# A change to a kernel

A Trainium2 kernel in raw Bass. Each change is traced through the code before it is run; then its result is given, and at the end why.

## The inputs

The reference program's inputs, by name, type and shape:

~~~text
x: float32 [64, 64, 256]
ctx_2048: float32 [64, 64, 256]
mask_BxS2_ff1: float32 [64, 64]
g_xattn: float32 [2]
g_ffn: float32 [2]
L0_xattn_Wq: float32 [64, 64]
L0_xattn_bq: float32 [64]
L0_xattn_Wk: float32 [64, 64]
L0_xattn_bk: float32 [64]
L0_xattn_Wv: float32 [64, 64]
L0_xattn_bv: float32 [64]
L0_xattn_Wo: float32 [64, 64]
L0_xattn_bo: float32 [64]
L0_ffn_router_w: float32 [256, 8]
L0_ffn_gate_proj: float32 [8, 256, 128]
L0_ffn_up_proj: float32 [8, 256, 128]
L0_ffn_down_proj: float32 [8, 128, 256]
L1_xattn_Wq: float32 [256, 256]
L1_xattn_bq: float32 [256]
L1_xattn_Wk: float32 [256, 256]
L1_xattn_bk: float32 [256]
L1_xattn_Wv: float32 [256, 256]
L1_xattn_bv: float32 [256]
L1_xattn_Wqf: float32 [64, 16]
L1_xattn_Wkf: float32 [64, 16]
L1_xattn_Wo: float32 [256, 256]
L1_xattn_bo: float32 [256]
L1_ffn_ln_w: float32 [256]
L1_ffn_ff_ln_w: float32 [256]
L1_ffn_wq: float32 [256, 2048]
L1_ffn_wk: float32 [256, 512]
L1_ffn_wv: float32 [256, 512]
L1_ffn_wo: float32 [2048, 256]
L1_ffn_wg: float32 [256, 16]
L1_ffn_w1: float32 [16, 256, 256]
L1_ffn_w3: float32 [16, 256, 256]
L1_ffn_w2: float32 [16, 256, 256]
~~~

## The kernel

This version passes the check below. Parts that the changes do not touch are left out, as marked.

~~~python
from contextlib import ExitStack
import numpy as np
import concourse.bass as bass
from concourse import mybir
fp32 = mybir.dt.float32
fp32r = mybir.dt.float32r
ALU = mybir.AluOpType
ACT = mybir.ActivationFunctionType
AX = mybir.AxisListType.X
BATCH, SEQ, DIM = 64, 64, 256
ROWS = BATCH * SEQ
PART = 128
# ... lines 13 to 20 left out
        self.live = not isinstance(k, int) or 0 <= self.n < TILES
    def plus(self, d):
        return Tile(self.k, self.c + d)
def past(eng, sem, count):
    if not (isinstance(count, int) and count <= 0):
        eng.wait_ge(sem, count)
# ... lines 27 to 42 left out
class Router:
    def __init__(self, nc, st, name, stage, h, c, EXPERTS, TOP, norm, GRP, slot=None, wk=None, expert=None, rows=None):
        sb = lambda n, s, d=fp32: st.enter_context(nc.sbuf_tensor(f"{name}_r_{n}", s, d))
        sem = lambda n: nc.alloc_semaphore(f"{name}_r_{n}")
# ... lines 47 to 94 left out
    def prepare(self, dve):
        dve.wait_ge(self.zeroed, 4)
        dve.wait_ge(self.const_in, 16 * (6 if self.norm == "rms" else 5))
        for k in range(self.KC if self.norm == "rms" else 0):
            dve.tensor_scalar(self.router[:, k, :], self.router[:, k, :], self.norm_w[:, k:k + 1], None, ALU.mult
                              ).then_inc(self.router_ready, 1)
    def spread(self, dve, g, row):
# ... lines 102 to 111 left out
        else:
            dve.tensor_tensor(var[:], mv[:, :, 0], mv[:, :, 0], ALU.mult).then_inc(self.stat, self.stat_ticks.one())
# ... lines 114 to 121 left out
    def centre(self, dve, g):
        dve.wait_ge(self.rstd_ready, g + 1)
        past(dve, self.row_ready, self.GRP * g)
        dve.scalar_tensor_tensor(out=self.shift[:], in0=self.mv[:, :, 0], scalar=-1.0, in1=self.rstd[:],
                                 op0=ALU.mult, op1=ALU.mult).then_inc(self.shift_ready, 1)
    def scale(self, act, g, row):
# ... lines 128 to 131 left out
        for i in range(self.GRP):
# ... lines 133 to 136 left out
            else:
                act.activation(self.rows[:, t, :], row(t), ACT.Copy, scale=self.rstd[:, i:i + 1]).then_inc(self.row_ready, 1)
# ... lines 139 to 145 left out
    def keep_turned(self, act, n, src, ht):
        act.wait_ge(self.t_ready, n + 1)
        past(act, self.s_ready, n // self.pieces)
        act.activation(ht, src, ACT.Copy).then_inc(self.ht_ready, 1)
# ... lines 150 to 159 left out
    def keep_scores(self, act, g, tiles, src):
# ... lines 161 to 163 left out
        act.activation(self.score[:, g * tiles:(g + 1) * tiles, 0:self.EXPERTS],
                       src.rearrange("p (t e) -> p t e", t=tiles), ACT.Copy).then_inc(self.score_out, 1)
    def choose(self, dve, first, tiles, graded):
# ... lines 167 to 173 left out
        dve.tensor_tensor(self.weight[:, s, :], self.score[:, s, 0:E], top8[:, s, 0:1].to_broadcast([PART, tiles, E]), ALU.subtract
# ... lines 175 to 194 left out
    def keep_ranks(self, act, src):
        act.wait_ge(self.rank_ready, 1)
        act.activation(self.kept[:], src[:, 0:self.EXPERTS * (self.n + 1)], ACT.Copy).then_inc(self.rank_out, 1)
    def place(self, dve):
# ... lines 199 to 213 left out
        self.sums = run[now]
        dve.wait_ge(route, ticks.n)
        dve.tensor_tensor(self.base[:], run[now][:, pad:], self.blocks_of[:], ALU.subtract).then_inc(route, ticks.one())
        dve.tensor_scalar(self.ended[:], run[now][:, pad:], self.order[:], None, ALU.is_le).then_inc(route, ticks.one())
        dve.wait_ge(route, ticks.n)
        dve.tensor_scalar(self.base[:], self.base[:], float(PART), 1.0, ALU.mult, ALU.add).then_inc(route, ticks.one())
# ... lines 220 to 224 left out
        dve.tensor_tensor(self.key[:], self.key[:], self.picked[:], ALU.mult).then_inc(route, ticks.one())
# ... lines 226 to 230 left out
    def limits(self, dve, out, more, done):
        E = self.EXPERTS
        dve.wait_ge(self.route, self.ticks.n)
        dve.tensor_scalar_add(out, self.sums[0:1, self.pad + E - self.TOP:self.pad + E], float(more)).then_inc(done, 1)
# ... lines 235 to 237 left out
    def keep_map(self, act, src):
        act.wait_ge(self.map_ready, 1)
        act.activation(self.map_row[:], src[0:1, 0:self.blocks], ACT.Copy).then_inc(self.map_out, 1)
# ... lines 241 to 243 left out
    def weigh(self, dve):
        E, n, route, ticks, weight, wsum = self.EXPERTS, self.n, self.route, self.ticks, self.weight, self.wsum
        dve.wait_ge(self.exp_ready, 1)
        dve.tensor_tensor(weight[:], weight[:], self.picked[:], ALU.mult).then_inc(route, ticks.one())
# ... lines 248 to 250 left out
        dve.reciprocal(wsum[:], wsum[:]).then_inc(route, ticks.one())
        dve.wait_ge(route, ticks.n)
        dve.tensor_tensor(weight[:], weight[:], wsum[:].unsqueeze(2).to_broadcast([PART, n, E]), ALU.mult
# ... lines 254 to 256 left out
        for k in range(self.TOP):
# ... lines 258 to 260 left out
            dve.tensor_tensor(same, same, weight[:], ALU.mult).then_inc(route, ticks.one())
# ... lines 262 to 293 left out
def stage_softmax_attention(nc, x_in, x_out, ctx, c):
    HEADS, GROUPS, KC, T, HALF, PAIRS = 16, 4, 8, 256, 2, 8
# ... lines 296 to 299 left out
    sb = lambda n, s, d=fp32: st.enter_context(nc.sbuf_tensor("soft_" + n, s, d))
    sem = lambda n: nc.alloc_semaphore("soft_" + n)
    with st:
# ... lines 303 to 317 left out
        rep = sb("rep", [PART, 4, GROUPS, 2 * T], fp32r)
        top = sb("top", [PART, 2, HALF, PART], fp32r)
        peak = sb("peak", [PART, 2, T], fp32r)
        vaug = sb("vaug", [PART, 4, HALF, HEADS, 32])
        prob = sb("prob", [PART, 4, 2, 2 * T])
        o_raw = sb("o_raw", [PART, 2, GROUPS, T])
        packed, sums = sb("packed", [PART, 2, T]), sb("sums", [PART, 2, T])
        rsum, on = sb("rsum", [PART, T]), sb("on", [PART, 2, T])
        y, xo = sb("y", [PART, 2, T]), sb("xo", [PART, KEEP, T])
        turned = sb("turned", [PART, T])
        route = Router(nc, st, "soft", "moe0", 0, c, 8, 2, "layer", 1)
        ps = lambda n, w: st.enter_context(nc.psum_tensor("soft_" + n, [PART, w], fp32))
        p_a, p_b = ps("pa", 4 * T), ps("pb", 4 * T)
        p_o, p_x = ([ps(f"{n}{i}", 2 * T) for i in range(2)] for n in ("po", "px"))
        moe_rows = c["moe_rows"] = [nc.dram_tensor(f"moe_rows{h}", (n * CLEAR, DIM), fp32, kind="Internal").ap()
# ... lines 333 to 342 left out
        qk_ready, qkrot_ready, v_ready = sem("qk"), sem("qkrot"), sem("v")
        cos_done, sin_done, roped_ready = sem("cosd"), sem("sind"), sem("roped")
        hi_ready, lo_ready, vaug_ready = sem("hi"), sem("lo"), sem("vaug")
        rep_in, peak_in = [sem(f"rep{i}") for i in range(4)], [sem(f"peak{i}") for i in range(2)]
        a_ready, a_done, peak_ready = sem("a"), sem("a_done"), sem("peak_out")
        b_ready, prob_ready, pv_done, o_out = sem("b"), sem("prob"), sem("pv"), sem("o_out")
        pack_in = [sem(f"pack{i}") for i in range(2)]
        rsum_ready, on_ready, wo_ready = sem("rsum"), sem("on"), sem("wo")
        y_ready, xo_ready = sem("y"), sem("xo")
        stored = [sem(f"stored{i}") for i in range(KEEP)]
        cleared = [sem(f"cleared{i}") for i in range(2)]
        route.tables(nc)
        NCONST = 6
        REP, PACK = 16 * 12, 16 * 8
        live = lambda n: 0 <= n < TILES
# ... lines 358 to 362 left out
        with nc.Block() as block:
# ... lines 364 to 412 left out
            def _(pool):
# ... lines 414 to 423 left out
                for i in every:
                    t = i - 3
                    if live(t):
                        pool.wait_ge(y_ready, t + 1)
# ... lines 428 to 439 left out
                    if live(t):
                        pool.wait_ge(o_out, GROUPS * (t + 1))
                        past(pool, on_ready, t - 1)
                        for j in range(4):
                            to = slice(32 * j, 32 * j + 32)
                            for row, dst in ((0, packed), (KC, sums)):
                                pool.dma_start(dst[to, t % 2, :], o_raw[32 * j + row:32 * j + row + KC, t % 2, :, :]
                                               ).then_inc(pack_in[t % 2], 16)
                    n = i + 4
                    if live(n):
# ... lines 450 to 452 left out
                        past(pool, lo_ready, n)
                        pool.tensor_tensor(roped[:], by_cos[:], by_sin[:], ALU.add).then_inc(roped_ready, 1)
                        pool.wait_ge(hi_ready, n + 1)
                        pool.tensor_tensor(parts[:, n % 2, 0:4:2, :], roped[:].rearrange("p (n t) -> p n t", n=2),
                                           parts[:, n % 2, 1:4:2, :].bitcast(fp32), ALU.subtract).then_inc(lo_ready, 1)
                    if live(t):
                        pool.wait_ge(rsum_ready, t + 1)
                        past(pool, wo_ready, t - 1)
                        pool.tensor_tensor(on[:, t % 2, :], packed[:, t % 2, :], rsum[:], ALU.mult).then_inc(on_ready, 1)
                    if RANK + 1 < i < TILES:
                        if i == RANK + 2:
                            pool.wait_ge(cleared[0], 16 * CLEARS[0])
                        route.send(pool, SENDS * (i - RANK - 2), SENDS * (i - RANK - 1))
                route.send(pool, SENDS * (TILES - RANK - 2), 2 * ROUTED)
            @block.scalar
            def _(act):
# ... lines 469 to 479 left out
                def keep(t, g):
                    if live(t):
                        act.wait_ge(pv_done, GROUPS * t + g + 1)
                        if g == 0:
                            past(act, pack_in[t % 2], PACK * (t // 2))
                        act.activation(o_raw[:, t % 2, g, :], p_o[g % 2][:, 0:T], ACT.Copy).then_inc(o_out, 1)
                for i in every:
# ... lines 487 to 506 left out
                    if live(n):
                        past(act, peak_in[n % 2], 64 * (n // 2))
                        act.activation(peak[0:HEADS, n % 2, :], p_x[0][0:HEADS, T:2 * T], ACT.Copy).then_inc(peak_ready, 1)
                    n = i + 3
                    if live(n):
                        past(act, pv_done, GROUPS * (n - 3))
                        act.activation(vaug[:, n % 4, :, :, 0:KC].rearrange("p c h k -> p (c h) k"),
                                       p_x[0][:, 0:T].rearrange("p (n k) -> p n k", k=KC), ACT.Copy).then_inc(vaug_ready, 1)
# ... lines 515 to 527 left out
                    if live(n):
                        act.wait_ge(roped_ready, n + 1)
                        past(act, rep_in[n % 4 - 2], REP * ((n - 2) // 4 + 1) if n >= 2 else 0)
                        act.activation(parts[:, n % 2, 1:4:2, :], roped[:].rearrange("p (n t) -> p n t", n=2), ACT.Copy
                                       ).then_inc(hi_ready, 1)
                    t = i - 2
                    if live(t):
                        act.wait_ge(wo_ready, t + 1)
# ... lines 536 to 538 left out
                        act.activation(y[:, t % 2, :], p_x[1][:, 0:T], ACT.Identity, bias=shift[:], scale=gate[:]
                                       ).then_inc(y_ready, 1)
            @block.vector
            def _(dve):
# ... lines 543 to 548 left out
                dve.tensor_scalar(shift[:], p_x[0][:, 7:8], cols[:, 4:5], gate[:], ALU.add, ALU.mult
                                  ).then_inc(shift_ready, 1)
                def rope(n, rotated):
# ... lines 552 to 556 left out
                    for s in range(2):
                        b = 2 * s + int(rotated)
                        dve.scalar_tensor_tensor(out=out[:, s * T:(s + 1) * T], in0=p_x[1][:, s * T:(s + 1) * T],
                                                 scalar=cols[:, b:b + 1], in1=table[:, s * T:(s + 1) * T],
                                                 op0=ALU.add, op1=ALU.mult).then_inc(done, 1)
# ... lines 562 to 573 left out
                for i in every:
# ... lines 575 to 593 left out
                    if live(new):
                        dve.wait_ge(rstd_ready, new + 1)
                        dve.scalar_tensor_tensor(out=low[:], in0=mv[:, 0:1], scalar=-1.0, in1=rstd[:],
                                                 op0=ALU.mult, op1=ALU.mult).then_inc(low_ready, 1)
# ... lines 598 to 604 left out
                    if i == RANK - 1:
                        route.tally(dve)
                    if i == RANK + 1:
                        route.place(dve)
                    if i == RANK + 3:
                        route.weigh(dve)
                    t = i - 1
                    if live(t):
                        dve.wait_ge(pack_in[t % 2], PACK * (t // 2 + 1))
                        past(dve, on_ready, t)
                        dve.reciprocal(rsum[:], sums[:, t % 2, :]).then_inc(rsum_ready, 1)
            @block.tensor
            def _(pe):
                pe.wait_ge(const_in, 16 * NCONST)
                pe.matmul(p_x[0][:, 0:8], w_out[:], cols[:], start=True, stop=True).then_inc(bias_mm, 1)
                pe.wait_ge(ident_ready, 1)
                pe.wait_ge(shift_ready, 1)
# ... lines 622 to 648 left out
                def values(i, g):
                    if not live(i):
                        return
                    pe.wait_ge(prob_ready, 2 * (PAIRS * i + 2 * g + 2))
                    pe.wait_ge(vaug_ready, i + 1)
                    past(pe, o_out, GROUPS * i + g - 1)
                    for sc in range(HALF):
                        for j in range(4):
                            mm = pe.matmul(p_o[g % 2][32 * j:32 * j + 32, 0:T], vaug[:, i % 4, sc, 4 * g + j, :],
                                           prob[:, (2 * g + j // 2) % 4, j % 2, sc * T:(sc + 1) * T],
                                           start=(sc == 0), stop=(sc == HALF - 1), tile_position=(0, 32 * j))
                    mm.then_inc(pv_done, 1)
                def project(n, rotated):
# ... lines 662 to 666 left out
                    else:
# ... lines 668 to 670 left out
                        past(pe, y_ready, n - 6)
# ... lines 672 to 674 left out
                for i in every:
# ... lines 676 to 678 left out
                    values(i - 1, 3)
# ... lines 680 to 684 left out
                    values(i, 0)
# ... lines 686 to 708 left out
                    values(i, 1)
                    both(i, 6)
                    t = i - 2
                    if live(t):
                        pe.wait_ge(on_ready, t + 1)
                        past(pe, sin_done, 2 * min(i + 5, TILES))
                        past(pe, y_ready, t)
                        pe.matmul(p_x[1][:, 0:T], w_out[:], on[:, t % 2, :], start=True, stop=True).then_inc(wo_ready, 1)
# ... lines 717 to 726 left out
                    values(i, 2)
# ... lines 728 to 751 left out
    for r, at in enumerate(rows):
# ... lines 753 to 764 left out
def stage_experts(nc, name, x_in, x_out, w_gate, w_up, w_down, c, EXPERTS, HIDDEN, TOP, norm, skip=None):
# ... lines 766 to 786 left out
    sem = lambda n: nc.alloc_semaphore(f"{name}_{n}")
    xs_rows = c["moe_rows"]
    ys_rows = [nc.dram_tensor(f"{name}_ys_rows", (SLOTS[0], DIM), fp32, kind="Internal").ap(), c["moe_ys"][0:SLOTS[1], :]]
    with st:
        def sb(n, s, d=fp32, of=st):
            return of.enter_context(nc.sbuf_tensor(f"{name}_{n}", s, d))
# ... lines 793 to 797 left out
        at = sb("at", [PART, 2, MC, PART])
# ... lines 799 to 815 left out
        bank = lambda n: st.enter_context(nc.psum_tensor(f"{name}_{n}", [PART, CHUNK], fp32))
# ... lines 817 to 825 left out
        at_mm, at_ready, y_mm, y_ready = sem("at_mm"), sem("at"), sem("y_mm"), sem("y")
# ... lines 827 to 839 left out
        with nc.Block() as block:
# ... lines 841 to 899 left out
            def _(pool):
# ... lines 901 to 921 left out
                for k in reversed(range(TOP)):
                    stored_to = pool.value_load(until[0:1, TOP - 1 - k:TOP - k], min_val=START[1] + 4, max_val=ALL + 3)
                    pool.wait_ge(y_ready, stored_to)
# ... lines 925 to 932 left out
            def _(act):
# ... lines 934 to 941 left out
                def high(e):
                    act.wait_ge(raw_in[e % RAWS], 32 * (e // RAWS + 1))
                    if norm == "layer":
                        act.activation(w_hi[:, e, :, :], raw[:, e % RAWS, :, :], ACT.Copy).then_inc(whi_ready, KC)
                    else:
                        for k in range(KC):
                            act.activation(w_hi[:, e, k, :], raw[:, e % RAWS, k, :], ACT.Copy, scale=route.norm_w[:, k:k + 1]
# ... lines 949 to 965 left out
                for b in range(-2, ALL + 2):
                    if b + 2 < EXPERTS:
                        high(b + 2)
                    if b + 2 < ALL:
                        act.wait_ge(xt_mm, b + 3)
                        past(act, gu_mm, b + 1)
                        act.activation(xt_hi[:, b % 2, :, :], p_t[b % 2][:, 0:DIM].rearrange("p (k t) -> p k t", k=KC),
                                       ACT.Copy).then_inc(xhi_ready, 1)
# ... lines 974 to 978 left out
                    if 0 <= b < ALL:
                        act.wait_ge(at_mm, b + 1)
                        past(act, y_mm, b - 1)
                        act.activation(at[:, b % 2, :, :], p_at[b % 2][:, 0:HIDDEN].rearrange("p (m t) -> p m t", m=MC),
                                       ACT.Copy).then_inc(at_ready, 1)
                    routing(b)
                    if b >= 2:
                        n = b - 2
                        act.wait_ge(y_ready, n + 1)
# ... lines 988 to 991 left out
            def _(dve):
                sums = Ticks()
# ... lines 994 to 1003 left out
                def routing(b):
# ... lines 1005 to 1018 left out
                    if b == WEIGH:
                        route.weigh(dve)
                        if norm == "layer":
                            dve.wait_ge(route.wk_ready, TOP)
                            dve.tensor_scalar(wk[:], wk[:], gate[:], None, ALU.mult).then_inc(gated, 1)
                            dve.wait_ge(gated, 1)
                def combine(t):
# ... lines 1026 to 1028 left out
                    for k in range(TOP):
# ... lines 1030 to 1034 left out
                        else:
                            op.then_inc(added, sums.one())
                    if norm == "rms":
                        dve.wait_ge(added, sums.n)
                        dve.scalar_tensor_tensor(out=row, in0=row, scalar=gate[:], in1=sk[:, t % SUMS, :],
                                                 op0=ALU.mult, op1=ALU.add).then_inc(final, 1)
                dve.wait_ge(table_in, 48)
                dve.wait_ge(gate_ready, 1)
                for b in range(-2, ALL + 1):
                    if b + 2 < EXPERTS:
                        low(b + 2)
                    if b + 2 < ALL:
                        dve.wait_ge(xhi_ready, b + 3)
                        past(dve, gu_mm, b + 1)
                        dve.tensor_tensor(xt_lo[:, b % 2, :, :], p_t[b % 2][:, 0:DIM].rearrange("p (k t) -> p k t", k=KC),
                                          xt_hi[:, b % 2, :, :].bitcast(fp32), ALU.subtract).then_inc(xlo_ready, 1)
                    if 0 <= b + 1 < ALL:
                        dve.wait_ge(silu_ready, b + 2)
                        past(dve, at_mm, b)
                        dve.tensor_tensor(act_f[:, (b + 1) % 2, :], silu[:, (b + 1) % 2, :],
                                          p_gu[(b + 1) % 2][:, HIDDEN:W2], ALU.mult).then_inc(act_ready, 1)
                    if b >= 1:
# ... lines 1057 to 1059 left out
                        dve.tensor_copy(ys[:, n % 3, :], p_y[n % 2][:, 0:DIM]).then_inc(y_ready, 1)
# ... lines 1061 to 1064 left out
                for n in range(ALL - 3, ALL):
                    dve.wait_ge(ys_out[n % 3], 16 * (n // 3 + 1))
                    dve.memset(spare[0:1, 1 + n % 3:2 + n % 3], 0.0).then_inc(y_ready, 1)
# ... lines 1068 to 1167 left out
def stage_linear_attention(nc, x_in, x_out, ctx, c):
    KC, TPC, HEADS, HC, F = 2, CHUNK // PART, 16, 16, 64
    PAIRS, HALF = HEADS // 2, 4
    E = HC + 1
    WQ, WK, WV, WFQ, WFK, WEND = 0, 512, 1024, 1536, 2048, 2560
    st = ExitStack()
    sb = lambda n, s, d=fp32: st.enter_context(nc.sbuf_tensor(f"la_{n}", s, d))
    sem = lambda n: nc.alloc_semaphore(f"la_{n}")
    with st:
# ... lines 1177 to 1195 left out
        on, o_t = sb("on", [PART, 2, DIM]), sb("o_t", [PART, 2, DIM])
        xr, y, xo = sb("xr", [PART, 2, DIM]), sb("y", [PART, DIM]), sb("xo", [PART, 2, DIM])
        bank = lambda n: st.enter_context(nc.psum_tensor(f"la_{n}", [PART, CHUNK], fp32))
# ... lines 1199 to 1209 left out
        q_mm, den_ready, on_ready = sem("q_mm"), sem("den"), sem("on")
        ot_mm, ot_ready, y_mm, y_ready, xo_ready = sem("ot_mm"), sem("ot"), sem("y_mm"), sem("y"), sem("xo")
        held, next_in = sem("held"), sem("next")
        stored = [sem(f"stored{i}") for i in range(2)]
        def live(ch):
            return not isinstance(ch.k, int) or 0 <= ch.n < CHUNKS
# ... lines 1216 to 1229 left out
        with nc.Block() as block:
# ... lines 1231 to 1276 left out
            def _(act):
                act.wait_ge(const_in, 16 * 7)
                act.activation(w_hi[:], raw, ACT.Copy).then_inc(whi_ready, 1)
                act.activation(gate[:], cols[:, 4:5], ACT.Tanh).then_inc(gate_ready, 1)
                def chunk_step(ch):
                    new = ch.plus(1)
                    for t in range(TPC):
                        r = Row(ch, t - 1)
                        for half in range(2):
                            if r.live:
# ... lines 1287 to 1289 left out
                                act.activation(kv[0:F, r.slot, HALF * half:HALF * half + HALF, :, 0, :],
                                               p_kv[0:F, 0:HALF * 2 * E].rearrange("p (a b e) -> p a b e", a=HALF, b=2),
                                               ACT.Copy).then_inc(kv_low, 1)
# ... lines 1293 to 1305 left out
                        if r.live:
                            act.wait_ge(ot_mm, r.n + 1)
                            past(act, y_mm, r.n - 1)
                            act.activation(o_t[:, r.slot, :], p_y[:, 0:DIM], ACT.Copy).then_inc(ot_ready, 1)
                program(act, chunk_step)
            @block.vector
            def _(dve):
                dve.wait_ge(const_in, 16 * 7)
                dve.wait_ge(whi_ready, 1)
                dve.tensor_tensor(w_lo[:], raw, w_hi[:].bitcast(fp32), ALU.subtract).then_inc(wlo_ready, 1)
# ... lines 1316 to 1326 left out
                def normalise(ch):
                    dve.wait_ge(rstd_ready, ch.n + 1)
                    past(dve, t_ready, TPC * ch.n)
                    for t in range(TPC):
                        dve.tensor_scalar(hn[:, t, :], rows[:, ch.slot, 0, t, :], mv[:, t, 0:1], rstd[:, t:t + 1],
                                          ALU.subtract, ALU.mult).then_inc(hn_ready, 1)
                def chunk_step(ch):
                    new = ch.plus(1)
                    for t in range(TPC):
                        now, r1, r2, r4 = Row(ch, t), Row(ch, t - 1), Row(ch, t - 2), Row(ch, t - 4)
                        for half in range(2):
                            if now.live:
                                dve.wait_ge(kf_mm, 2 * now.n + half + 1)
                                past(dve, kv_mm, 2 * (now.n - 1))
                                dve.tensor_scalar(kf[:, now.slot, half * CHUNK:(half + 1) * CHUNK], p_k[:], 0.0,
                                                  mask[:, bass.ds(now.n, 1)], ALU.max, ALU.mult).then_inc(kf_ready, 1)
# ... lines 1343 to 1359 left out
                            for m in due(t, half, *TRANSPOSE) if live(new) else ():
                                dve.wait_ge(thi_ready, TPC * new.n + m + 1)
                                at = slice(m * PART, (m + 1) * PART)
                                dve.tensor_tensor(t_lo[:, new.slot, :, :, at],
                                                  p_t[:].rearrange("p (x k t) -> p x k t", x=2, k=KC),
                                                  t_hi[:, new.slot, :, :, at].bitcast(fp32), ALU.subtract
                                                  ).then_inc(tlo_ready, 1)
                            for m in due(t, half, *QK) if live(new) else ():
                                dve.wait_ge(qkhi_ready, 4 * new.n + m + 1)
                                dve.scalar_tensor_tensor(out=qk_lo[:, new.slot, m, :], in0=p_p[m % 2][:],
                                                         scalar=cols[:, m:m + 1],
                                                         in1=qk_hi[:, new.slot, m, :].bitcast(fp32),
                                                         op0=ALU.add, op1=ALU.subtract).then_inc(qklo_ready, 1)
                            if r4.live and half == 1:
# ... lines 1374 to 1376 left out
                                dve.tensor_tensor(y[:], p_y[:, DIM:2 * DIM], bo[:], ALU.add).then_inc(y_ready, 1)
                                dve.wait_ge(y_ready, r4.n + 1)
                                dve.wait_ge(xr_s[r4.slot], 16 * (r4.turn + 1))
                                dve.scalar_tensor_tensor(out=xo[:, r4.slot, :], in0=y[:], scalar=gate[:],
                                                         in1=xr[:, r4.slot, :], op0=ALU.mult, op1=ALU.add).then_inc(xo_ready, 1)
                            if r2.live:
# ... lines 1383 to 1386 left out
                                sums = p_q[:, 0:HALF * 2 * E].rearrange("p (a h e) -> p a h e", a=HALF, h=2)
                                dve.tensor_scalar_add(den[:], sums[:, :, :, HC], 1e-8).then_inc(den_ready, 1)
                                dve.wait_ge(den_ready, 2 * n + 1)
                                dve.reciprocal(rden[:], den[:]).then_inc(den_ready, 1)
                                dve.wait_ge(den_ready, 2 * n + 2)
                                dve.tensor_tensor(on[:, r2.slot, half * PART:(half + 1) * PART].rearrange("p (a h e) -> p a h e", a=HALF, h=2),
                                                  sums[:, :, :, 0:HC], rden[:].unsqueeze(3).to_broadcast([PART, HALF, 2, HC]),
                                                  ALU.mult).then_inc(on_ready, 1)
                program(dve, chunk_step)
            @block.tensor
            def _(pe):
# ... lines 1398 to 1405 left out
                def output(r):
                    pe.wait_ge(ot_ready, r.n + 1)
                    past(pe, y_ready, r.n)
# ... lines 1409 to 1412 left out
                def chunk_step(ch):
                    new = ch.plus(1)
                    for t in range(TPC):
                        now, r1, r2, r3, r4 = (Row(ch, t - d) for d in range(5))
                        for half in range(2):
# ... lines 1418 to 1479 left out
                            if r2.live:
# ... lines 1481 to 1484 left out
                                past(pe, on_ready, 2 * r2.n + half)
# ... lines 1486 to 1494 left out
                        if r3.live:
                            pe.wait_ge(on_ready, 2 * (r3.n + 1))
                            past(pe, ot_ready, r3.n)
                            past(pe, y_ready, r3.n)
                            for k in range(KC):
                                mm = pe.transpose(p_y[:, k * PART:(k + 1) * PART],
                                                  on[:, r3.slot, k * PART:(k + 1) * PART], ident[:])
                            mm.then_inc(ot_mm, 1)
                program(pe, chunk_step)
def _layout_linear_attention(a):
    f = np.float32
    wq, wk, wv, wo = (np.asarray(a[f"L1_xattn_W{n}"]) for n in "qkvo")
# ... lines 1507 to 1519 left out
    return {"la_w": np.ascontiguousarray(np.concatenate([block(wq.T), block(wk.T), block(wv.T)] + feats, 1)),
            "la_w_out": np.ascontiguousarray(wo.T.reshape(2, PART, DIM).transpose(1, 0, 2)),
            "la_cols": cols, "la_mask": mask, "la_bv": np.tile(bv, (PART, 1)), "la_bo": np.tile(bo, (PART, 1)),
            "ident": np.eye(PART, dtype=f)}
QHEADS, KVHEADS, HD, RQ = 32, 8, 64, 4
def stage_causal_attention(nc, x_in, z_out, c):
    KC, PAIRS, TPC, M5 = 2, 4, CHUNK // PART, RQ + 1
# ... lines 1527 to 1534 left out
    sb = lambda n, s, d=fp32: st.enter_context(nc.sbuf_tensor(f"ca_{n}", s, d))
    sem = lambda n: nc.alloc_semaphore(f"ca_{n}")
    with st:
# ... lines 1538 to 1552 left out
        top, sums, rsum = (sb(n, [PART, 16]) for n in ("top", "sums", "rsum"))
        pt = sb("pt", [PART, 2, CHUNK])
        ot_hi, ot_lo = (sb(n, [PART, RQ, 2 * PART], fp32r) for n in ("ot_hi", "ot_lo"))
        route = Router(nc, st, "ca", "moe1", 0, c, 16, 4, "rms", TPC)
        bank = lambda n, w=1: st.enter_context(nc.psum_tensor(f"ca_{n}", [PART, w * CHUNK], fp32))
        p_s, p_p, p_t = bank("ps", 2), bank("pp"), bank("p_t")
        p_o, p_y = [bank(f"po{i}") for i in range(2)], [bank(f"py{i}") for i in range(2)]
# ... lines 1560 to 1570 left out
        sum_ready, rsum_ready, pn_ready = sem("sum"), sem("rsum"), sem("pn")
        pt_mm, pt_ready = sem("pt_mm"), sem("pt")
        pv_ready, othi_ready, otlo_ready = sem("pv"), sem("othi"), sem("otlo")
        y_ready, zn_ready = sem("y"), sem("zn")
# ... lines 1575 to 1594 left out
        live = lambda n: 0 <= n < STEPS
# ... lines 1596 to 1613 left out
        with nc.Block() as block:
            @block.sync
            def _(sp):
# ... lines 1617 to 1629 left out
                for n in steps:
# ... lines 1631 to 1638 left out
                    if j < 2 and 0 <= ch < CHUNKS:
                        sp.wait_ge(v_ready, TPC * ch + 2 * j + 2)
                        past(sp, pv_ready, SPC * ch + j - 1)
# ... lines 1642 to 1657 left out
            def _(pool):
# ... lines 1659 to 1670 left out
                for n in steps:
# ... lines 1672 to 1677 left out
                    if live(n):
                        pool.wait_ge(rsum_ready, n + 1)
                        probs = sm[:, n % 2, :].rearrange("p (g k) -> p g k", k=SEQ)
                        pool.tensor_tensor(probs, probs, rsum[:].unsqueeze(2).to_broadcast([PART, 16, SEQ]), ALU.mult
# ... lines 1682 to 1695 left out
            def _(act):
                act.wait_ge(const_in, 16 * NCONST)
                for n in range(PIECES):
                    cuts = scaled(n)
                    for i, (lo, hi, k) in enumerate(cuts):
                        op = act.activation(w_hi[:, n * PIECE + lo:n * PIECE + hi], raw[:, n * PIECE + lo:n * PIECE + hi], ACT.Copy,
# ... lines 1702 to 1704 left out
                def fetch(u, m):
# ... lines 1706 to 1709 left out
                    act.activation(q_f[:, p % 2, :], p_p[:], ACT.Copy).then_inc(qf_ready, 1)
                def turned(n, t):
                    if live(n):
                        act.wait_ge(pt_mm, 2 * n + t + 1)
                        past(act, pv_ready, n)
                        act.activation(pt[:, t, :], p_t[:], ACT.Copy).then_inc(pt_ready, 1)
                for n in steps:
                    now = projected(n)
                    for u, m in now[0:1]:
                        fetch(u, m)
                    turned(n - 1, 0)
                    if live(n):
                        act.wait_ge(sm_ready, n + 1)
                        act.activation(sm[:, n % 2, :], sm[:, n % 2, :], ACT.Exp).then_inc(prob_ready, 1)
# ... lines 1724 to 1729 left out
                    if j < 2 and 0 <= ch < CHUNKS:
                        for t in (2 * j, 2 * j + 1):
                            act.wait_ge(v_mm, TPC * ch + t + 1)
                            if t % 2 == 0:
                                past(act, pv_ready, SPC * ch + j - 1)
                                past(act, vs_in[j], 32 * ch)
                            act.activation(v[:, t, :], p_p[:], ACT.Copy).then_inc(v_ready, 1)
                    new = fresh(n, 4)
                    if new is not None:
                        for h, turned_rows in enumerate((p_t, p_p)):
                            act.wait_ge(t_ready, 2 * new + h + 1)
                            act.activation(ht_hi[:, :, 2 * h * PART:(2 * h + 2) * PART],
                                           turned_rows[:].rearrange("p (k t) -> p k t", k=KC), ACT.Copy).then_inc(hthi_ready, 1)
                    if live(n - 1):
                        for rho in range(2):
                            act.wait_ge(pv_ready, n)
                            past(act, y_ready, n - 1)
                            act.activation(ot_hi[:, rho:RQ:2, :].rearrange("p r (t q) -> p r t q", t=2),
                                           p_o[rho][:].rearrange("p (t r q) -> p r t q", t=2, r=2), ACT.Copy
                                           ).then_inc(othi_ready, 1)
                    new = fresh(n, 3)
                    if new is not None:
                        act.wait_ge(rstd_ready, 2 * new + 2)
                        past(act, t_ready, 2 * new)
                        past(act, route.s_ready, min(new - 2, ROUTED))
                        for t in range(TPC):
                            act.activation(hn[:, t, :], z[:, new % ZB, t, :], ACT.Copy, scale=rstd[:, t:t + 1]
# ... lines 1757 to 1773 left out
            def _(dve):
# ... lines 1775 to 1777 left out
                def low(n):
                    dve.wait_ge(whi_ready, n + 1)
                    cuts = scaled(n)
                    for i, (lo, hi, k) in enumerate(cuts):
                        cut = slice(n * PIECE + lo, n * PIECE + hi)
                        if k is None:
                            op = dve.tensor_tensor(w_lo[:, cut], raw[:, n * PIECE + lo:n * PIECE + hi], w_hi[:, cut].bitcast(fp32), ALU.subtract)
                        else:
                            op = dve.scalar_tensor_tensor(out=w_lo[:, cut], in0=raw[:, n * PIECE + lo:n * PIECE + hi], scalar=norm_w[:, k:k + 1],
                                                          in1=w_hi[:, cut].bitcast(fp32), op0=ALU.mult, op1=ALU.subtract)
                        if i == len(cuts) - 1:
                            op.then_inc(wlo_ready, 1)
                def statistics(ch, norm):
# ... lines 1791 to 1802 left out
                    if norm == 2:
                        dve.tensor_tensor(var_eps[:], mv[:, :, 0], mv[:, :, 0], ALU.mult).then_inc(square, 1)
# ... lines 1805 to 1809 left out
                def normalise(ch):
                    dve.wait_ge(rstd_ready, 2 * ch + 1)
                    for t in range(TPC):
                        rows = z[:, ch % ZB, t, :]
                        dve.tensor_scalar(rows, rows, mv[:, t, 0:1], rstd[:, t:t + 1],
                                          ALU.subtract, ALU.mult).then_inc(z_ready, 1)
                def rope(u, m, swapped_halves):
# ... lines 1817 to 1826 left out
                    dve.tensor_tensor(out.rearrange("p (b s) -> p b s", s=SEQ), src.rearrange("p (b s) -> p b s", s=SEQ),
                                      tab[int(m == RQ)][:].unsqueeze(1).to_broadcast([PART, CHUNK // SEQ, SEQ]),
                                      ALU.mult).then_inc(done, 1)
                for n in steps:
# ... lines 1831 to 1833 left out
                    if live(n):
                        dve.wait_ge(s_ready, n + 1)
                        past(dve, sm_ready, n)
                        dve.tensor_reduce(top[:], groups(p_s[:]), AX, ALU.max).then_inc(top_ready, 1)
                        dve.wait_ge(top_ready, n + 1)
                        past(dve, pt_mm, 2 * (n - 1))
                        dve.tensor_tensor(groups(sm[:, n % 2, :]), groups(p_s[:]),
                                          top[:].unsqueeze(2).to_broadcast([PART, 16, SEQ]), ALU.subtract
                                          ).then_inc(sm_ready, 1)
                    for u, m in projected(n - 1)[-1:]:
                        rope(u, m, True)
                    for u, m in now[0:1]:
                        rope(u, m, False)
                    if live(n):
                        dve.wait_ge(prob_ready, n + 1)
                        dve.tensor_reduce(sums[:], groups(sm[:, n % 2, :]), AX, ALU.add).then_inc(sum_ready, 1)
                        dve.wait_ge(sum_ready, n + 1)
                        past(dve, pn_ready, n)
                        dve.reciprocal(rsum[:], sums[:]).then_inc(rsum_ready, 1)
# ... lines 1853 to 1856 left out
                    if summed(n) is not None:
                        old, h = summed(n)
                        dve.wait_ge(y_ready, SPC * old + 6 + h + 1)
# ... lines 1860 to 1890 left out
                    if new is not None:
                        for h, turned_rows in enumerate((p_t, p_p)):
                            dve.wait_ge(hthi_ready, 2 * new + h + 1)
                            at = slice(2 * h * PART, (2 * h + 2) * PART)
                            dve.tensor_tensor(ht_lo[:, :, at], turned_rows[:].rearrange("p (k t) -> p k t", k=KC),
                                              ht_hi[:, :, at].bitcast(fp32), ALU.subtract).then_inc(htlo_ready, 1)
                    if live(n - 1):
                        for rho in range(2):
                            dve.wait_ge(othi_ready, 2 * (n - 1) + rho + 1)
                            at = ot_hi[:, rho:RQ:2, :].rearrange("p r (t q) -> p r t q", t=2)
                            dve.tensor_tensor(ot_lo[:, rho:RQ:2, :].rearrange("p r (t q) -> p r t q", t=2),
                                              p_o[rho][:].rearrange("p (t r q) -> p r t q", t=2, r=2), at.bitcast(fp32),
                                              ALU.subtract).then_inc(otlo_ready, 1)
            @block.tensor
            def _(pe):
                pe.wait_ge(const_in, 16 * NCONST)
                pe.wait_ge(const_r, 2)
                def products(out, pairs, start=True, stop=True):
                    todo = [xy for lh, ll, rh, rl in pairs for xy in ((lh, rh), (lh, rl), (ll, rh))]
# ... lines 1910 to 1912 left out
                def project(u, m):
# ... lines 1914 to 1924 left out
                    if m == RQ - 1 and kp == 2:
                        pe.wait_ge(v_ready, TPC * ch + 4)
                    width = QHEADS * HD if m < RQ else KVHEADS * HD
                    at = WQ + (RQ * kp + m) * PART if m < RQ else WK + kp * PART
# ... lines 1929 to 1942 left out
                def score(n):
# ... lines 1944 to 1950 left out
                    for t in range(2):
                        for r in range(RQ):
                            at = (t * RQ + r) * SEQ
                            for s in range(2):
                                for b in range(2):
                                    rows, tok = slice(HD * s, HD * s + HD), (2 * h + t) * PART + b * SEQ
                                    mm = pe.matmul(p_s[SEQ * b:SEQ * b + SEQ, s * CHUNK + at:s * CHUNK + at + SEQ],
                                                   qk[rows, u % 2, r, tok:tok + SEQ], qk[rows, u % 2, RQ, tok:tok + SEQ],
                                                   start=False, stop=(t == 1 and r == RQ - 1), tile_position=(HD * s, SEQ * b))
# ... lines 1960 to 1981 left out
                def values(n):
                    if not live(n):
                        return
                    u, h = n // 2, n % 2
                    ch, kp = u // PAIRS, u % PAIRS
                    pe.wait_ge(pt_ready, 2 * n + 2)
                    past(pe, otlo_ready, 2 * n)
                    if n % SPC < 2:
                        pe.wait_ge(v_ready, TPC * ch + 2 * h + 2)
                        pe.wait_ge(vs_in[h], 32 * (ch + 1))
                    for t in range(2):
                        for b in range(2):
                            for rho in range(2):
                                for s in range(2):
                                    rows, at = slice(HD * rho, HD * rho + HD), (2 * kp + s) * HD
                                    quarter = lambda a: a.rearrange("p (t r b q) -> p t r b q", t=2, r=2, b=2)
                                    mm = pe.matmul(quarter(p_o[rho][HD * s:HD * s + HD, :])[:, t, :, b, :],
                                                   (v if rho == b else vs)[rows, 2 * h + t, at:at + HD],
                                                   pt[rows, t, :].rearrange("p (s r b q) -> p s r b q", s=2, r=2, b=2)[:, s, :, b, :],
                                                   start=True, stop=True, tile_position=(HD * rho, HD * s))
                    mm.then_inc(pv_ready, 1)
                def project_out(n, t):
# ... lines 2004 to 2007 left out
                    if t == 0:
                        pe.wait_ge(otlo_ready, 2 * (n + 1))
# ... lines 2010 to 2012 left out
                    mm = products(p_y[h][:, t * DIM:(t + 1) * DIM],
                                  [(ot_hi[:, r, tok], ot_lo[:, r, tok],
                                    w_hi[:, WO + (RQ * kp + r) * DIM:WO + (RQ * kp + r + 1) * DIM],
                                    w_lo[:, WO + (RQ * kp + r) * DIM:WO + (RQ * kp + r + 1) * DIM]) for r in range(RQ)],
                                  start=(kp == 0 and t == 0), stop=(kp == PAIRS - 1 and t == 1))
                    if t == 1:
                        mm.then_inc(y_ready, 1)
                for n in steps:
                    now = projected(n)
                    if live(n):
                        score(n)
                    for u, m in now[0:1]:
                        project(u, m)
                    turn(n - 1, 0)
                    for u, m in now[1:2]:
                        project(u, m)
                    turn(n - 1, 1)
# ... lines 2030 to 2040 left out
                    if new is not None:
# ... lines 2042 to 2044 left out
                        for h, rows in enumerate((p_t, p_p)):
                            for t in range(2):
                                for k in range(KC):
                                    mm = pe.transpose(rows[:, k * DIM + t * PART:k * DIM + (t + 1) * PART],
                                                      hn[:, 2 * h + t, k * PART:(k + 1) * PART], ident[:])
                            mm.then_inc(t_ready, 1)
                    values(n - 1)
                    project_out(n - 2, 1)
                    r = routing(n, 6)
                    if r is not None:
                        past(pe, pt_ready, 2 * n)
                        pe.wait_ge(qf_ready, M5 * (PAIRS * (r + 2) + 1))
                        for h, turned_rows in enumerate((p_t, p_p)):
                            route.turn(pe, TPC * r + 2 * h, 2, turned_rows, ident[:])
# ... lines 2059 to 2068 left out
def _layout_causal_attention(a):
# ... lines 2070 to 2077 left out
    wq, wk, wv, wo = (np.asarray(a[f"L1_ffn_w{n}"]) for n in "qkvo")
    block = lambda w: w.reshape(2, PART, -1).transpose(1, 0, 2).reshape(PART, -1)
    wq = wq.reshape(DIM, 4, 2, RQ, HD).transpose(0, 1, 3, 2, 4).reshape(DIM, -1)
    wo = wo.reshape(4, 2, RQ, HD, DIM).transpose(0, 2, 1, 3, 4).reshape(16, PART, DIM).transpose(1, 0, 2)
    w = np.concatenate([block(wq), block(wk), block(wv), wo.reshape(PART, -1)], 1)
# ... lines 2083 to 2119 left out
~~~

## The check

Each version is built for the chip and then run in the instruction-level simulator with its race detector on. The run must end, and the outputs must be finite and agree with the reference within bounds. A version can fail by a data race, a semaphore race, a deadlock, NaN or inf, wrong values, a read of memory that it has not written, or a refusal by the build. The simulator fills memory that was never written with NaN and refuses most reads of bytes that still belong to an earlier tile.

## Change 1, to the kernel above

~~~diff
--- before.py
+++ after.py
@@ -322,7 +322,7 @@
         prob = sb("prob", [PART, 4, 2, 2 * T])
         o_raw = sb("o_raw", [PART, 2, GROUPS, T])
         packed, sums = sb("packed", [PART, 2, T]), sb("sums", [PART, 2, T])
-        rsum, on = sb("rsum", [PART, T]), sb("on", [PART, 2, T])
+        on = sb("on", [PART, 2, T])
         y, xo = sb("y", [PART, 2, T]), sb("xo", [PART, KEEP, T])
         turned = sb("turned", [PART, T])
         route = Router(nc, st, "soft", "moe0", 0, c, 8, 2, "layer", 1)
@@ -347,7 +347,7 @@
         a_ready, a_done, peak_ready = sem("a"), sem("a_done"), sem("peak_out")
         b_ready, prob_ready, pv_done, o_out = sem("b"), sem("prob"), sem("pv"), sem("o_out")
         pack_in = [sem(f"pack{i}") for i in range(2)]
-        rsum_ready, on_ready, wo_ready = sem("rsum"), sem("on"), sem("wo")
+        on_ready, wo_ready = sem("on"), sem("wo")
         y_ready, xo_ready = sem("y"), sem("xo")
         stored = [sem(f"stored{i}") for i in range(KEEP)]
         cleared = [sem(f"cleared{i}") for i in range(2)]
@@ -456,9 +456,9 @@
                         pool.tensor_tensor(parts[:, n % 2, 0:4:2, :], roped[:].rearrange("p (n t) -> p n t", n=2),
                                            parts[:, n % 2, 1:4:2, :].bitcast(fp32), ALU.subtract).then_inc(lo_ready, 1)
                     if live(t):
-                        pool.wait_ge(rsum_ready, t + 1)
+                        pool.wait_ge(pack_in[t % 2], PACK * (t // 2 + 1))
                         past(pool, wo_ready, t - 1)
-                        pool.tensor_tensor(on[:, t % 2, :], packed[:, t % 2, :], rsum[:], ALU.mult).then_inc(on_ready, 1)
+                        pool.tensor_tensor(on[:, t % 2, :], packed[:, t % 2, :], sums[:, t % 2, :], ALU.divide).then_inc(on_ready, 1)
                     if RANK + 1 < i < TILES:
                         if i == RANK + 2:
                             pool.wait_ge(cleared[0], 16 * CLEARS[0])
@@ -608,11 +608,6 @@
                         route.place(dve)
                     if i == RANK + 3:
                         route.weigh(dve)
-                    t = i - 1
-                    if live(t):
-                        dve.wait_ge(pack_in[t % 2], PACK * (t // 2 + 1))
-                        past(dve, on_ready, t)
-                        dve.reciprocal(rsum[:], sums[:, t % 2, :]).then_inc(rsum_ready, 1)
             @block.tensor
             def _(pe):
                 pe.wait_ge(const_in, 16 * NCONST)
~~~

### Trace

**Step 1. The hunks.**
- Line 325: the SBUF tensor `rsum` [128, 256] of the softmax stage goes, and `on` stays.
- Line 350: the semaphore `rsum_ready` goes.
- Lines 459-461 (Pool): the wait becomes `pack_in[t % 2]` at `PACK * (t // 2 + 1)`. The multiply by `rsum` becomes `ALU.divide` of `packed[:, t % 2, :]` by `sums[:, t % 2, :]`.
- Lines 611-615 (DVE): `t = i - 1`, the `pack_in` wait, the `on_ready` wait and the reciprocal all go.

**Step 2. Leftover names.** Does any printed line of this stage still use `rsum` or `rsum_ready`? Both definitions, the one Pool use and the one DVE use are all in the diff. The `rsum` and `rsum_ready` at lines 1552 and 1560-1570 belong to `stage_causal_attention`, which makes its own. The removed `t` ended the DVE loop body, so no printed line reads it afterwards. SBUF shrinks by 1 KiB per partition.

**Step 3. Does the new wait cover the data?** For one t, Pool issues 4 values of `j` times 2 destinations, each `.then_inc(pack_in[t % 2], 16)`. That is 8 × 16 = 128 = `PACK`.
- t = 0: `pack_in[0] >= 128`, all eight DMAs of tile 0.
- t = 1: `pack_in[1] >= 128`.
- t = 2: `pack_in[0] >= 256`, tiles 0 and 2.
- t = 5: `pack_in[1] >= 128 * 3 = 384`, tiles 1, 3 and 5.
- Last, TILES - 1: 128 times the number of tiles of that parity.

Each threshold equals the whole of what has been issued, so no partial count passes it. The Trainium skill's page "DMA: Bandwidth & Descriptors" warns that two DMAs sharing a semaphore may fill a count early. Here the wait asks for the full sum of all eight, and the next DMAs on that semaphore come from tile t + 2, later in Pool's program. Only the intended increments can meet it.

**Step 4. Same t in issue and use?** Lines 428-439 are left out and set the `t` of the issuing block. Between `if live(t):` at line 440 and the changed one, the printed assignment is `n = i + 4`; lines 450-452 are left out. The old code waited for `rsum_ready` at `t + 1` against a DVE reciprocal of `t = i - 1`, which fits t = i - 1 on Pool too. Between these two lines the printed lines show no other value of `t`.

**Step 5. Can Pool hang on its own DMAs?** The eight DMAs stand earlier in the same iteration. They depend on `o_out >= GROUPS * (t + 1)`, waited for before they are issued, and on no later Pool instruction. Between lie `roped` and `lo`, which use `hi_ready` from ACT. ACT's `keep` for t waits for `pack_in[t % 2]` at `PACK * (t // 2)`: for t = 2 that is 128, tile 0's DMAs, two tiles back. The old path also made Pool wait, through DVE, for these same DMAs, so a link is dropped and no cycle is added.

**Step 6. Slot reuse of `packed` and `sums`.** Who keeps tile t + 2's DMAs from overwriting `sums` while the divide of t reads it? The issue waits `past(pool, on_ready, t - 1)`. For tile 2 that is `on_ready >= 1`, the completed operation of tile 0; for tile 5 it is 4, the operation of tile 3. The increment rides on the divide that now reads both buffers. Formerly the reciprocal was the reader of `sums`; now one completion covers both reads, and this line closes the question.

**Step 7. Write of `on`.** `past(pool, wo_ready, t - 1)` remains: tile 2 needs `wo_ready >= 1`, the matmul on slot 0. PE waits `on_ready >= t + 1`; there is still one increment per tile, so PE's counts are unchanged.

**Step 8. ACT's wait on `pack_in`.** For t = 3 it needs `pack_in[1] >= 128`. Tile 3's increments need `o_out >= 16`, which includes ACT's own group 3 of tile 3, issued after that wait. The wait therefore cannot be met by a later batch.

**Step 9. Waits lost on DVE.** DVE loses `pack_in` and `on_ready`. The second guarded `rsum` against overwrite, and `rsum` is gone. The first guarded the read of `sums`, now on Pool. Could they have ordered something else? They tied DVE to tile i - 1's `o_out`, and through it to `pv_done`. The DVE writes printed here have own links in part: `low` waits for `rstd_ready`, and the rope outputs are read by Pool under `roped_ready`. The guards at 552-556, 575-593 and 598-604 are left out, so it cannot be shown whether one leaned on the removed waits.

**Step 10. Waits lost on Pool.** `rsum_ready` also ordered Pool after a DVE instruction late in iteration i. `route.send` from i = RANK + 2 uses what `route.place` on DVE made at RANK + 1. The body of `send` is left out; only the `cleared[0]` wait is printed. A send with neither its own wait on `place` nor another wait that covers it would be exposed now. Routing operations carry their own semaphore `route`, which makes such a dependence unlikely but does not exclude it.

**Step 11. Operand legality.** All three operands are [128, 256] fp32 in SBUF starting at partition 0, with the same inner extent 256. No PSUM is touched, so the Trainium skill's rule in "PSUM — Partial Sum Buffer" that GpSimd cannot reach PSUM is kept. Whether a Pool `tensor_tensor` accepts divide the Trainium skill does not say. This is the open build risk.

**Step 12. Values.** Are all 128 rows of the divisor written? Each DMA maps 8 partitions × 4 groups of `o_raw` into 32 rows, and four `j` give 128, for `packed` from row 0 and `sums` from row `KC` = 8. The reciprocal took these same entries as divisors, so no new zero appears. A direct quotient differs from reciprocal times value only by rounding.

**Step 13. Neighbours on Pool.** The preceding `lo` operation writes `parts`, which the divide does not read. One Q7 hazard between consecutive Pool instructions is a read of what the previous one wrote; here DMAs wrote it, behind a completed semaphore.

**Step 14. Weighing.** The riskiest new access is the Pool read of `sums[:, t % 2, :]`; `pool.wait_ge(pack_in[t % 2], PACK * (t // 2 + 1))` closes its arrival, and `past(pool, on_ready, t - 1)` its reuse. What remains is the legality of divide on Pool first, at build, and then an unseen dependence on the dropped DVE links. No printed line shows a fault, so the forecast is a pass.

Verdict before the run: it passes the check (chance of passing: 73 in 100).

### Result

The version was refused by the build.

~~~text
AssertionError: tensor_tensor on nc.gpsimd: divide with in0 dt.float32, in1 dt.float32 and out dt.float32 has no Pool-engine datapath: with a floating-point out the Pool engine runs only pow, or add, subtract and mult on floating-point inputs (neuron-cc: NCC_IBIR766 "the Pool engine only supports pow/add/subtract/mult for float TensorTensor", or NCC_IXCG966 / NCC_IXCG083 when in0 is a 32- or 64-bit integer); use nc.vector.tensor_tensor
  line 2112, in kernel: build(nc, a, out, scratch)
  line 2084, in build: stage_softmax_attention(nc, a["x"], scratch[0], a["ctx"], a)
  line 412, in stage_softmax_attention: @block.gpsimd
  line 461, in _: pool.tensor_tensor(on[:, t % 2, :], packed[:, t % 2, :], sums[:, t % 2, :], ALU.divide).then_inc(on_ready, 1)
~~~

## Why change 1 failed

Another version passed the same check. Against the failing version (the hunks that bear on the fault; 6 others are left out):

~~~diff
--- before.py
+++ after.py
@@ -322,7 +322,7 @@
         prob = sb("prob", [PART, 4, 2, 2 * T])
         o_raw = sb("o_raw", [PART, 2, GROUPS, T])
         packed, sums = sb("packed", [PART, 2, T]), sb("sums", [PART, 2, T])
-        on = sb("on", [PART, 2, T])
+        rsum, on = sb("rsum", [PART, T]), sb("on", [PART, 2, T])
         y, xo = sb("y", [PART, 2, T]), sb("xo", [PART, KEEP, T])
         turned = sb("turned", [PART, T])
         route = Router(nc, st, "soft", "moe0", 0, c, 8, 2, "layer", 1)
@@ -347,7 +347,7 @@
         a_ready, a_done, peak_ready = sem("a"), sem("a_done"), sem("peak_out")
         b_ready, prob_ready, pv_done, o_out = sem("b"), sem("prob"), sem("pv"), sem("o_out")
         pack_in = [sem(f"pack{i}") for i in range(2)]
-        on_ready, wo_ready = sem("on"), sem("wo")
+        rsum_ready, on_ready, wo_ready = sem("rsum"), sem("on"), sem("wo")
         y_ready, xo_ready = sem("y"), sem("xo")
         stored = [sem(f"stored{i}") for i in range(KEEP)]
         cleared = [sem(f"cleared{i}") for i in range(2)]
@@ -456,9 +456,9 @@
                         pool.tensor_tensor(parts[:, n % 2, 0:4:2, :], roped[:].rearrange("p (n t) -> p n t", n=2),
                                            parts[:, n % 2, 1:4:2, :].bitcast(fp32), ALU.subtract).then_inc(lo_ready, 1)
                     if live(t):
-                        pool.wait_ge(pack_in[t % 2], PACK * (t // 2 + 1))
+                        pool.wait_ge(rsum_ready, t + 1)
                         past(pool, wo_ready, t - 1)
-                        pool.tensor_tensor(on[:, t % 2, :], packed[:, t % 2, :], sums[:, t % 2, :], ALU.divide).then_inc(on_ready, 1)
+                        pool.tensor_tensor(on[:, t % 2, :], packed[:, t % 2, :], rsum[:], ALU.mult).then_inc(on_ready, 1)
                     if RANK + 1 < i < TILES:
                         if i == RANK + 2:
                             pool.wait_ge(cleared[0], 16 * CLEARS[0])
@@ -608,6 +608,11 @@
                         route.place(dve)
                     if i == RANK + 3:
                         route.weigh(dve)
+                    t = i - 1
+                    if live(t):
+                        dve.wait_ge(pack_in[t % 2], PACK * (t // 2 + 1))
+                        past(dve, on_ready, t)
+                        dve.reciprocal(rsum[:], sums[:, t % 2, :]).then_inc(rsum_ready, 1)
             @block.tensor
             def _(pe):
                 pe.wait_ge(const_in, 16 * NCONST)
~~~

The build stops at the changed Pool line, `pool.tensor_tensor(on[:, t % 2, :], packed[:, t % 2, :], sums[:, t % 2, :], ALU.divide)`. The deciding rule comes from the message: with a floating-point output, a `tensor_tensor` on `nc.gpsimd` runs only pow, or add, subtract and mult on floating-point inputs. `packed`, `sums` and `on` are declared through `sb`, whose default dtype is `fp32`, so in0, in1 and out are all float32 and `ALU.divide` falls outside that set. The refusal comes when the line is emitted; no semaphore, slot or value plays a part.

The repair restores `rsum` and `rsum_ready`. The division goes back to the Vector engine as `dve.reciprocal(rsum[:], sums[:, t % 2, :]).then_inc(rsum_ready, 1)`, after the wait on `pack_in[t % 2]`. Pool again runs `ALU.mult` on `packed` and `rsum[:]`, which the message allows. This is a cure, since the forbidden operation is gone. The message itself suggests another engine, `nc.vector.tensor_tensor`.

The passing kernel's other Pool float operations printed, such as `ALU.add` on `by_cos` and `by_sin` and `ALU.subtract` into `parts`, stay inside the permitted set.

On a chip. The build refuses this version, so no program exists and nothing reaches a chip.

The trace in hindsight. Step 11 found the place and left it open: "Whether a Pool `tensor_tensor` accepts divide the Trainium skill does not say. This is the open build risk." Step 14 ranked it first and still forecast a pass.

The printed code gave a hint, though not the rule. Every Pool `tensor_tensor` shown uses add, subtract or mult, and the kernel took the trouble of a reciprocal on the Vector engine followed by a Pool multiply, with an extra buffer and semaphore. A missing divide on Pool would explain that choice. The exact list of operations stands in the message.

The recounts hold: 8 DMAs of 16 give 128, equal to `PACK`, and the thresholds for t = 0, 1, 2 and 5 are right. Step 2 cites wrong lines: counted from the omission marks, the `rsum` and `rsum_ready` of `stage_causal_attention` stand at lines 1553 and 1571, not at 1552 and 1560-1570; its conclusion is not affected. Step 13 states the Q7 hazard only for the preceding instruction, and no fault follows from it here. The dropped DVE links of steps 9 and 10 are back in the passing version; whether anything leaned on them is not run.

To carry over. When a change gives a Pool `tensor_tensor` a new ALU operation on floating-point operands, check that operation against pow, add, subtract and mult before tracing any semaphore; here `ALU.divide` was refused at build.
